# A change to a kernel

A Trainium2 kernel in raw Bass. Each change is traced through the code before it is run; then its result is given, and at the end why.

## The inputs

From the reference program:

~~~python
kernel_name = 'mk_adj_resnorm_d4_adj_r2_62e921'
~~~

The reference program's inputs, by name, type and shape:

~~~text
x: float32 [64, 128, 128]
adj: float32 [64, 128, 128]
L0_gnn_Wq: float32 [128, 128]
L0_gnn_Wk: float32 [128, 128]
L0_gnn_Wv: float32 [128, 128]
L1_gnn_W_l: float32 [128, 128]
L1_gnn_W_r: float32 [128, 128]
L1_gnn_w_attn: float32 [16]
L2_gnn_W1: float32 [256, 128]
L2_gnn_b1: float32 [128]
L2_gnn_W2: float32 [128, 128]
L2_gnn_b2: float32 [128]
L2_gnn_gamma: float32 [128]
L2_gnn_beta: float32 [128]
L3_gnn_weight: float32 [128, 128]
L3_gnn_bias: float32 [128]
~~~

## The kernel

This version passes the check below. Parts that the changes do not touch are left out, as marked.

~~~python
from contextlib import ExitStack
import concourse.bass as bass
from concourse import mybir
F32 = mybir.dt.float32
ALU = mybir.AluOpType
ACT = mybir.ActivationFunctionType
AX = mybir.AxisListType
P = 128
B = 64
HEADS = 8
HF = P // HEADS
SLOPE = 0.2
# ... lines 13 to 19 left out
TILES = 10
ECAP = TILES * P
CHUNK = 512
CHUNKS = -(-ECAP // CHUNK)
Q = 4
# ... lines 25 to 31 left out
class Steps:
    def __init__(self, eng, sem, base=0):
        self.eng, self.sem, self.base, self.n = eng, sem, base, 0
    def add(self, instruction):
        instruction.then_inc(self.sem, 1)
        self.n += 1
    def wait(self):
        self.eng.wait_ge(self.sem, self.base + self.n)
# ... lines 40 to 44 left out
    for pos in range(4):
        step(0, pos, False)
    with eng.Fori(1, NG // 4 - 1) as K:
        for pos in range(4):
# ... lines 49 to 56 left out
def layer0(nc, e):
    c = ExitStack()
    with c:
        def sb(name, shape, dt=F32):
            return c.enter_context(nc.sbuf_tensor("a_" + name, shape, dt))
        def sem(name):
            return c.enter_context(nc.semaphore("a_" + name))
        cur, ident = e.cur, e.ident
        xin, ain, x_in = e.xin, e.ain, e.x_in
# ... lines 66 to 71 left out
        top = sb("top", [P, 2, G])
# ... lines 73 to 77 left out
        res = sb("res", [P, G, P])
        mean = sb("mean", [P, G])
        junk = sb("junk", [P, 2, P])
        xT_mm, xT_ok, t_mm, t_ok, xv_mm, xv_ok, s_mm = (sem(k) for k in (
            "xT_mm", "xT_ok", "t_mm", "t_ok", "xv_mm", "xv_ok", "s_mm"))
        top_ok, ex_ok, pr_ok, prT_mm, prT_ok, o_mm, cen_ok, sq_ok = (sem(k) for k in (
            "top_ok", "ex_ok", "pr_ok", "prT_mm", "prT_ok", "o_mm", "cen_ok", "sq_ok"))
        res_ok, seq_f, seq_b = sem("res_ok"), sem("seq_f"), sem("seq_b")
        bX, bT, bV, bS, bP, bO = e.banks[:6]
        with nc.Block() as block:
# ... lines 88 to 94 left out
            def _(pe):
                def step(K, pos, inner):
# ... lines 97 to 138 left out
            def _(act):
                def step(K, pos, inner):
# ... lines 141 to 174 left out
            def _(v):
                def step(K, pos, inner):
# ... lines 177 to 220 left out
def prepare(nc, e):
    c = ExitStack()
    with c:
        def sem(name):
            return c.enter_context(nc.semaphore("p_" + name))
# ... lines 226 to 230 left out
        with nc.Block() as block:
# ... lines 232 to 239 left out
            def _(pe):
                pe.wait_ge(mask_ok, 3)
                pe.matmul(bank[:, 0:B], below[:, :], e.deg[:, 0, :], start=True, stop=True)
                pe.matmul(bank[:, P:P + 2 * B], ones[:, :], e.deg[:, :, :], start=True, stop=True).then_inc(sum_mm, 1)
# ... lines 244 to 260 left out
def chunk(k):
    return slice(CHUNK * k, min(CHUNK * (k + 1), ECAP))
def width(k):
    return chunk(k).stop - chunk(k).start
def tiles(k):
    return range(4 * k, min(4 * k + 4, TILES))
# ... lines 267 to 278 stand in the diff
    v.wait_ge(s.a_in[b], 16 * (4 * K + pos // 2) + 16)
    if late or pos > 0:
        v.wait_ge(s.c_ok, n)
    q.add(v.tensor_tensor_scan(s.number[:, :], e.ones[:, :], s.ain[:, b, :], e.first[:, bass.ds(n, 1)], ALU.mult, ALU.add))
    if late:
# ... lines 284 to 286 left out
def start_rows(act, e, s, K, pos, late):
    n = 8 * K + pos
    if late:
        act.wait_ge(s.si_ok, n)
    act.activation(s.after[:, :], e.number1[:, :], ACT.Relu, bias=e.unfirst[:, bass.ds(n, 1)]).then_inc(s.after_ok, 1)
# ... lines 292 to 298 left out
def shorten_rows(act, s, K, pos, late):
# ... lines 300 to 303 left out
    act.copy(s.SIb[:, :], s.SI[:, pos % 4, :].bitcast(F32)).then_inc(s.sib_ok, 1)
def split_low(v, s, bank, K, pos, late, hi_count):
# ... lines 306 to 309 left out
    v.tensor_tensor(s.lo[:, :], bank[:, 0:2 * P], s.hi[:, :].bitcast(F32),
                    ALU.subtract).then_inc(s.lo_ok, 1)
# ... lines 312 to 324 left out
def evacuate_rows(act, s, bank, K, pos, k):
    n = 8 * K + pos
    act.wait_ge(s.s_mm, 3 * n + k + 1)
    act.copy(s.SIT[:, pos % s.row_slots, tiles(k).start:tiles(k).stop, :],
             bank[:, 0:width(k)].rearrange("p (j i) -> p j i", i=P)).then_inc(s.sit_ok, 1)
def gather_pairs(pe, s, bank, pos, k):
    w, cs, r = width(k), chunk(k), pos % 4
    pe.matmul(bank[:, 0:w], s.hi[:, 0:P], s.SJ[:, pos % s.slots, cs], start=True, stop=False)
# ... lines 333 to 351 stand in the diff
        act.wait_ge(s.sq_ok, Q * i + q + 1)
        act.activation(s.junk[:, :], e.cur[:, Q * i + q, :], ACT.Square,
                       accum_out=e.sqsum[:, bass.ds(Q * i + q, 1)]).then_inc(s.sq_ok, 1)
def layer1_packed(nc, e):
    c = ExitStack()
    with c:
        def sb(name, shape, dt=F32):
            return c.enter_context(nc.sbuf_tensor("b_" + name, shape, dt))
        def sem(name):
            return c.enter_context(nc.semaphore("b_" + name))
        LAG = 14
        R = 8
        W = P + HEADS
# ... lines 365 to 370 left out
        s.after = sb("after", [P, ECAP], BF16)
        s.SI = sb("SI", [P, 4, ECAP], F32R)
        s.SIb = sb("SIb", [P, ECAP], BF16)
        s.slots = 4
        s.SJ = sb("SJ", [P, 4, ECAP], F32R)
# ... lines 376 to 383 stand in the diff
        s.junk = sb("junk", [P, P])
        s.mean = sb("mean", [P, Q])
        s.res = sb("res", [P, Q, P])
# ... lines 387 to 389 left out
        es = sb("es", [2 * H, ECAP])
        mark = sb("mark", [H, ECAP + 1])
# ... lines 392 to 398 stand in the diff
        s.seq_p = sem("seq_p")
        s.after_ok = sem("after_ok")
# ... lines 401 to 406 left out
        s.sit_ok = sem("sit_ok")
        s.xT_mm = sem("xT_mm")
# ... lines 409 to 413 left out
        s.cen_ok = sem("cen_ok")
# ... lines 415 to 420 left out
        sit_in = [sem(f"sit_in{b}") for b in range(2)]
# ... lines 422 to 428 left out
        z_ok = sem("z_ok")
        ex_ok = sem("ex_ok")
        at_mm = sem("at_mm")
        at_ok = sem("at_ok")
# ... lines 433 to 438 stand in the diff
        ring = e.banks[0:3]
        bU = e.banks[3:5]
# ... lines 441 to 443 left out
        def weighted(n, inner):
            return inner or LAG <= n < B + LAG
        def summed(n, inner):
            return inner or LAG < n <= B + LAG
        def soft(n, k):
            return n % R == k and R <= n <= B + k
        def finished(n):
            return n % Q == 3 and n >= LAG + 5
        def joined(n):
# ... lines 453 to 458 stand in the diff
            return m // R + 1
        def pair_bank(pos, k):
            return bU[(pos + k) % 2]
        with nc.Block() as block:
            @block.sync
            def _(sp):
                def step(K, pos, inner):
# ... lines 466 to 477 left out
                    if inner or 0 <= m < B:
# ... lines 479 to 486 left out
                        sp.wait_ge(s.sit_ok, 3 * n - 6)
                        sp.dma_start(e.sit_v[:, m, :].rearrange("p (j i) -> p j i", i=P),
                                     s.SIT[:, b, :, :]).then_inc(sit_out[b], 16)
                    m = n - LAG - 2
                    b, r = m % 2, 16 * (m // 2 + 1)
                    if inner or 0 <= m < B:
                        if inner or m >= 2:
                            sp.wait_ge(o_mm, m - 1)
                        sp.wait_ge(sj_out[b], r)
                        sp.wait_ge(gr_out[b], r)
# ... lines 497 to 503 stand in the diff
            @block.gpsimd
            def _(pool):
# ... lines 506 to 509 left out
            def _(pe):
                def transpose_exponentials(bank, half):
                    for j in range(TILES // 2):
                        a = P * (TILES // 2 * half + j)
                        o = pe.transpose(bank[:, H * j:H * j + H], top[:, a:a + P], e.ident[0:H, 0:H])
                    o.then_inc(at_mm, 1)
                def step(K, pos, inner):
                    n = 8 * K + pos
                    g, m, o = n + 1, n - LAG, n - LAG - 1
                    mb, ob = (pos - LAG) % 2, (pos - LAG - 1) % 2
                    A, N, S, O = scored(n, inner), scored(n + 1, inner), weighted(n, inner), summed(n, inner)
                    T = soft(n, 6)
                    def gather(k):
                        if inner or 3 * n + k >= 2:
                            pe.wait_ge(v_ok, 3 * n + k - 1)
                        gather_pairs(pe, s, pair_bank(pos, k), pos, k)
                    def score(k):
                        pe.wait_ge(v_ok, 3 * n + k + 1)
                        out = bE[:, chunk(k)]
                        pe.matmul(out, e.put_w[:, pos, :], vv[:, (pos + k) % 2, 0:width(k)], start=(pos == 0), stop=False)
                        pe.matmul(out, e.put_m[:, pos, :], s.SI[:, pos % 4, chunk(k)], start=False,
                                  stop=(pos == R - 1)).then_inc(e_mm, 1)
                    if A:
# ... lines 533 to 561 stand in the diff
                        if inner or m > 0:
                            pe.wait_ge(w_ok, 3 * m)
                        for k in range(CHUNKS):
                            if k == 0 and T:
                                pe.wait_ge(at_ok, 2 * K)
                            if k == 1 and O:
                                pe.wait_ge(os_ok, o + 1)
                            for j in tiles(k):
# ... lines 570 to 584 stand in the diff
                        pe.wait_ge(s.c_ok, g + 1)
                        pe.wait_ge(s.si_ok, g + 1)
                        if T:
                            pe.wait_ge(at_ok, 2 * K)
                        for k in range(CHUNKS):
                            if S:
                                pe.wait_ge(w_ok, 3 * m + k + 1)
                            number_columns(pe, s, ring[k], pos + 1, k)
                    if A:
                        score(1)
                    if N:
                        pe.wait_ge(s.xT_ok, g + 1)
                        pe.matmul(pair_bank(pos, 1)[:, 0:2 * P], s.xT[:, :], e.WlrT[:, :, :], start=True, stop=True).then_inc(s.p_mm, 1)
                    if A:
                        score(2)
                    if N:
                        pe.wait_ge(s.sib_ok, g + 1)
                        pe.wait_ge(s.sj_ok, 3 * g + 2)
                        transpose_rows(pe, e, s, ring[1], 0)
# ... lines 604 to 613 stand in the diff
                    g, m, o = n + 1, n - LAG, n - LAG - 1
                    mb = (pos - LAG) % 2
                    A, N, N2 = scored(n, inner), scored(n + 1, inner), scored(n + 2, inner)
                    S, O = weighted(n, inner), summed(n, inner)
                    def slope(k):
# ... lines 619 to 621 left out
                        act.mul(vv[:, (pos + k) % 2, 0:width(k)], pair_bank(pos, k)[:, 0:width(k)], SLOPE).then_inc(t_ok, 1)
                    def keep_exponentials(bank, half):
                        act.wait_ge(at_mm, 2 * K - 1 + half)
                        if n > R + 6:
                            act.wait_ge(w_ok, 24 * K - 24)
                            act.wait_ge(wa_ok, 8 * K - 8)
                        act.copy(aT[:, TILES // 2 * half:TILES // 2 * (half + 1), :],
# ... lines 629 to 640 stand in the diff
                            act.wait_ge(z_ok, K - 1)
                        act.copy(es[:, :], bE[:, 0:ECAP]).then_inc(es_ok, 1)
                    if O:
# ... lines 644 to 658 stand in the diff
                        slope(2)
                    if N2:
                        start_rows(act, e, s, K, pos + 2, True)
                    if N:
# ... lines 663 to 665 left out
                        act.copy(s.hi[:, :], pair_bank(pos, 1)[:, 0:2 * P]).then_inc(s.hi_ok, 1)
                        if inner or g >= 2:
# ... lines 668 to 685 stand in the diff
                select_rows(v, e, s, 0, 0, False)
                def step(K, pos, inner):
                    n = 8 * K + pos
                    g, m = n + 1, n - LAG
                    r, mb = (pos - LAG) % R, (pos - LAG) % 2
                    A, N, N2, S = scored(n, inner), scored(n + 1, inner), scored(n + 2, inner), weighted(n, inner)
# ... lines 692 to 725 left out
                    if soft(n, 4):
                        z.n = 4
                        z.wait()
                        backward(0, top[:, HALF:HALF + 1])
                    if soft(n, 5):
                        z.n = 5
                        z.wait()
# ... lines 733 to 740 stand in the diff
                            att = aT[:, 4 * k:4 * k + rr, HEADS * r:HEADS * (r + 1)]
                            v.tensor_tensor(wt[:, mb, 4 * k:4 * k + rr, 0:P].rearrange("p r (h f) -> p r h f", h=HEADS),
                                            ring[k][:, 0:P * rr].rearrange("p (r h f) -> p r h f", r=rr, h=HEADS),
# ... lines 744 to 751 stand in the diff
                                              part[:, :, 0:P].rearrange("p q (h f) -> p q h f", h=HEADS),
                                              rden[:, :, :].unsqueeze(3).broadcast_to([P, Q, HEADS, HF]), ALU.mult))
# ... lines 754 to 766 stand in the diff
                    if N:
                        if inner or g >= 4:
                            v.wait_ge(s.u_mm, 3 * g - 9)
# ... lines 770 to 780 stand in the diff
        def sb(name, shape, dt=F32):
            return c.enter_context(nc.sbuf_tensor("c_" + name, shape, dt))
        def sem(name):
            return c.enter_context(nc.semaphore("c_" + name))
        s = Packed()
# ... lines 786 to 792 stand in the diff
        s.junk = sb("junk", [P, P])
        s.mean = sb("mean", [P, Q])
        s.res = sb("res", [P, Q, P])
        h = sb("h", [P, CHUNKS, CHUNK])
        ysq = sb("ysq", [P, CHUNKS, CHUNK])
        var = sb("var", [P, CHUNKS, 4])
        z = sb("z", [P, 2, TILES, P])
        zz = sb("zz", [P, 2, TILES, 2 * P], F32R)
        rest = sb("rest", [P, Q, P])
        bb = sb("bb", [P, Q, P])
        sj_in = [sem(f"sj_in{b}") for b in range(4)]
        si_in = [sem(f"si_in{b}") for b in range(4)]
        sit_in = [sem(f"sit_in{b}") for b in range(4)]
        s.x_ok = sem("x_ok")
        s.xT_mm = sem("xT_mm")
# ... lines 808 to 812 left out
        s.cen_ok = sem("cen_ok")
# ... lines 814 to 820 left out
        z_ok = sem("z_ok")
        zh_ok = sem("zh_ok")
        zl_ok = sem("zl_ok")
# ... lines 824 to 829 stand in the diff
        bY = e.banks[5:8]
        bO = e.duo[:, :].rearrange("p (q a f) -> p q a f", q=Q, f=P)
# ... lines 832 to 837 left out
        def part(n, pos, inner, k):
            return pos % Q == k % Q and (inner or Q + k <= n <= B + k)
        def batches(K, pos):
            return 8 // Q * K + pos // Q
        def pair_bank(pos, k):
            return bU[(pos + k) % 2]
        def rounds(K, pos):
            return 16 * (2 * K + pos // 4 + 1)
        with nc.Block() as block:
            @block.sync
            def _(sp):
                def step(K, pos, inner):
# ... lines 850 to 856 left out
                    if inner or 0 <= m < B:
                        if inner or m >= 4:
                            sp.wait_ge(o_mm, m - 3)
                        sp.dma_start(s.SIT[:, (pos - 1) % 4, :, :].bitcast(F32),
                                     e.sit_v[:, m, :].rearrange("p (j i) -> p j i", i=P)).then_inc(sit_in[(pos - 1) % 4], 16)
                every_step(sp, step, 1, 2)
# ... lines 863 to 868 stand in the diff
                    n = 8 * K + pos
                    g = n + 1
                    A, N, S = gathered(n, inner), gathered(n + 1, inner), summed(n, inner)
                    N2 = gathered(n + 2, inner)
                    def gather(n, pos, k):
                        w, cs, r = width(k), chunk(k), pos % 4
                        bank = pair_bank(pos, k)
# ... lines 876 to 881 left out
                    def mlp(k):
                        pe.wait_ge(h_ok, 3 * n + k + 1)
                        if inner or n >= 1:
                            pe.wait_ge(z_ok, 3 * n + k - 2)
                        last = tiles(k).stop - 1
                        pe.matmul(bY[k][:, 0:width(k)], e.ones3[:, :], e.b2x[:, 0:width(k)], start=True, stop=False)
                        for j in tiles(k):
                            a = P * (j - 4 * k)
                            d = pe.matmul(bY[k][:, a:a + P], h[:, k, a:a + P], e.W2c[:, :], start=False, stop=(j == last))
                        d.then_inc(y_mm, 1)
                    if N2:
# ... lines 893 to 899 stand in the diff
                        m, r = n - 2, (pos - 2) % 4
                        pe.wait_ge(zl_ok, 3 * n - 3)
                        pe.wait_ge(sit_in[r], 16 * (2 * K + (pos - 2) // 4 + 1))
                        if r == 0 and (inner or m >= Q):
                            pe.wait_ge(o_read, batches(K, pos))
                        for j in range(TILES):
                            d = pe.matmul(bO[:, r, :, :], s.SIT[:, r, j, :], zz[:, pos % 2, j, :],
                                          start=(j == 0), stop=(j == TILES - 1))
                        d.then_inc(o_mm, 1)
                    if A:
                        mlp(0)
                    if N2:
                        pe.wait_ge(xT_ok, n + 3)
                        pe.matmul(bP[:, P:3 * P], xT[:, :], e.W1s[:, :, :], start=True, stop=True).then_inc(p_mm, 1)
                    if A:
                        gather(n, pos, 2)
                        mlp(1)
                    if N:
# ... lines 918 to 921 left out
                    if A:
                        mlp(2)
# ... lines 924 to 930 stand in the diff
                    A, N, N2 = gathered(n, inner), gathered(n + 1, inner), gathered(n + 2, inner)
                    N3 = gathered(n + 3, inner)
                    def rectify(n, pos, k):
                        act.wait_ge(s.u_mm, 3 * n + k + 1)
                        if inner or n >= 1:
                            act.wait_ge(y_mm, 3 * n + k - 2)
                        act.activation(h[:, k, 0:width(k)], pair_bank(pos, k)[:, 0:width(k)], ACT.Relu,
                                       bias=e.b1c[:, 0:1]).then_inc(h_ok, 1)
# ... lines 939 to 943 left out
                    def root(n, k):
                        sd = var[:, k, 0:len(tiles(k))]
                        act.wait_ge(sum_ok, 3 * n + k + 1)
                        act.activation(sd, sd, ACT.Sqrt, bias=e.eps[:, 0:1], scale=1.0 / P).then_inc(root_ok, 1)
                    def keep_high(n, b, k):
                        act.wait_ge(z_ok, 3 * n + k + 1)
                        if inner or n >= 2:
                            act.wait_ge(o_mm, n - 1)
                        act.copy(zz[:, b, tiles(k).start:tiles(k).stop, 0:P],
                                 z[:, b, tiles(k).start:tiles(k).stop, :]).then_inc(zh_ok, 1)
                    F = followed(n, inner)
                    if F:
                        square(n - 1, 2)
# ... lines 957 to 968 stand in the diff
                        act.wait_ge(p_mm, n + 3)
# ... lines 970 to 980 stand in the diff
                            act.wait_ge(o_read, batches(K, pos) - 1)
                        act.copy(rest[:, :, :], bO[:, :, 1, :]).then_inc(rest_ok, 1)
                    if part(n, pos, inner, 5):
                        squares(act, e, s, batches(K, pos) - 2, range(0, Q // 2))
# ... lines 985 to 998 stand in the diff
                def step(K, pos, inner):
                    n = 8 * K + pos
                    g = n + 1
                    A, N, N2 = gathered(n, inner), gathered(n + 1, inner), gathered(n + 2, inner)
                    def total(n, k):
                        r = len(tiles(k))
                        v.wait_ge(ysq_ok, 3 * n + k + 1)
                        if inner or n >= 1:
                            v.wait_ge(z_ok, 3 * n + k - 2)
                        v.tensor_reduce(var[:, k, 0:r], ysq[:, k, 0:width(k)].rearrange("p (j f) -> p j f", f=P),
                                        AX.X, ALU.add).then_inc(sum_ok, 1)
                    def scale(n, b, k):
# ... lines 1011 to 1016 left out
                        v.tensor_tensor(z[:, b, 4 * k:4 * k + r, :], bY[k][:, 0:width(k)].rearrange("p (j f) -> p j f", f=P),
                                        var[:, k, 0:r].unsqueeze(2).broadcast_to([P, r, P]), ALU.mult).then_inc(z_ok, 1)
                    def keep_low(n, b, k):
                        js = slice(tiles(k).start, tiles(k).stop)
                        v.wait_ge(zh_ok, 3 * n + k + 1)
# ... lines 1022 to 1048 stand in the diff
                        total(n, 0)
                    if N2:
                        v.wait_ge(hi_ok, n + 3)
                        if inner or n >= 2:
                            v.wait_ge(s.u_mm, 3 * n - 3)
# ... lines 1054 to 1060 stand in the diff
                        v.wait_ge(rest_ok, i + 1)
                        if inner or n > Q + 1:
                            v.wait_ge(s.cen_ok, i)
# ... lines 1064 to 1085 stand in the diff
class Masks:
    pass
def dense_masks(nc, c, e):
    m = Masks()
    def sb(name, shape):
        return c.enter_context(nc.sbuf_tensor("m_" + name, shape, F32))
# ... lines 1092 to 1100 left out
    with nc.Block() as block:
# ... lines 1102 to 1115 left out
        def _(pe):
            pe.transpose(banks[1][0:HEADS, 0:P], e.hsel[:, :], e.ident[:, :]).then_inc(heads_mm, 1)
# ... lines 1118 to 1120 left out
        def _(v):
            v.wait_ge(masks, 3)
            v.tensor_scalar(m.Wpad[:, P - HEADS:P], e.hsel[:, :], e.wcol[:, 0:1], None, ALU.mult)
            v.tensor_copy(rep8[:, :].rearrange("k (r h) -> k r h", h=HEADS),
                          e.ident[0:HEADS, 0:HEADS].unsqueeze(1).broadcast_to([HEADS, RT, HEADS])).then_inc(made, 1)
# ... lines 1126 to 1131 left out
def layer1_dense(nc, e):
    c = ExitStack()
    with c:
        def sb(name, shape, dt=F32):
            return c.enter_context(nc.sbuf_tensor("gb_" + name, shape, dt))
        def sem(name):
            return c.enter_context(nc.semaphore("gb_" + name))
        cur, ident = e.cur, e.ident
        ain = sb("ain", [P, P])
        xin = sb("xin", [P, P])
# ... lines 1142 to 1149 left out
        top = sb("top", [P, 1])
# ... lines 1151 to 1154 left out
        res = sb("res", [P, P])
        mean = sb("mean", [P, 1])
# ... lines 1157 to 1273 left out
def layer2_dense(nc, e):
    c = ExitStack()
    with c:
        def sb(name, shape, dt=F32):
            return c.enter_context(nc.sbuf_tensor("gc_" + name, shape, dt))
        def sem(name):
            return c.enter_context(nc.semaphore("gc_" + name))
        cur, ident = e.cur, e.ident
        ain = sb("ain", [P, P])
        aT = sb("aT", [P, P])
        xin = sb("xin", [P, P])
# ... lines 1285 to 1292 left out
        bb = sb("bb", [P, P])
        res = sb("res", [P, P])
        mean = sb("mean", [P, 1])
# ... lines 1296 to 1403 left out
def layer3(nc, e):
    c = ExitStack()
    with c:
        def sb(name, shape, dt=F32):
            return c.enter_context(nc.sbuf_tensor("d_" + name, shape, dt))
        def sem(name):
            return c.enter_context(nc.semaphore("d_" + name))
        cur, ident = e.cur, e.ident
# ... lines 1412 to 1417 left out
        res = sb("res", [P, G, P])
        mean = sb("mean", [P, G])
        sums = sb("sums", [P, 2, G])
        scale = sb("scale", [P, 2, G])
        junk = sb("junk", [P, G, P])
        a_in = [sem(f"a_in{b}") for b in range(4)]
        norm_ok, sum_ok, root_ok, xd_ok, aT_mm, aT_ok, g_mm, g_ok, o_mm, cen_ok, sq_ok = (
# ... lines 1425 to 1429 left out
        with nc.Block() as block:
# ... lines 1431 to 1449 left out
            def _(pe):
                def step(K, pos, inner):
# ... lines 1452 to 1479 left out
            def _(act):
                def step(K, pos, inner):
                    n = 4 * K + pos
                    f, h, fb = n + 2, n + 1, (pos + 2) % 4
                    if group(f, inner):
                        for g in range(G):
                            act.activation(cur[:, f * G + g, :], cur[:, f * G + g, :], ACT.Copy,
                                           scale=e.rstd[:, bass.ds(f * G + g, 1)]).then_inc(norm_ok, 1)
# ... lines 1488 to 1516 left out
            def _(v):
                def step(K, pos, inner):
# ... lines 1519 to 1562 left out
                    if group(n - 1, inner):
                        inverse = scale[:, (pos - 1) % 2, :]
                        part = cur[:, bass.ds((n - 1) * G, G), :]
# ... lines 1566 to 1570 left out
def roots(nc, e, tag):
    c = ExitStack()
    with c:
        root_ok, rstd_ok = (c.enter_context(nc.semaphore(tag + k)) for k in ("root_ok", "rstd_ok"))
        with nc.Block() as block:
            @block.scalar
            def _(act):
                act.activation(e.rstd[:, :], e.sqsum[:, :], ACT.Sqrt, bias=e.eps[:, 0:1],
                               scale=1.0 / P).then_inc(root_ok, 1)
# ... lines 1580 to 1593 left out
def normalise(nc, e, tag):
    c = ExitStack()
    with c:
        root_ok, rstd_ok, scaled = (c.enter_context(nc.semaphore(tag + k)) for k in ("root_ok", "rstd_ok", "scaled"))
        with nc.Block() as block:
            @block.scalar
            def _(act):
                act.activation(e.rstd[:, :], e.sqsum[:, :], ACT.Sqrt, bias=e.eps[:, 0:1],
                               scale=1.0 / P).then_inc(root_ok, 1)
            @block.vector
            def _(v):
# ... lines 1605 to 1607 left out
                with v.Fori(0, NG) as n:
                    part = e.cur[:, bass.ds(n * G, G), :]
# ... lines 1610 to 1620 left out
def adjacency_stack(nc, x, adj, Wq, Wk, Wv, W_l, W_r, w_attn, W1, b1, W2, b2, gamma, beta,
                    weight, bias, out):
    ctx = ExitStack()
    with ctx:
        def sb(name, shape, dt=F32):
            return ctx.enter_context(nc.sbuf_tensor(name, shape, dt))
        def pb(name, shape, dt=F32):
            return ctx.enter_context(nc.psum_tensor(name, shape, dt))
        def sem(name):
            return ctx.enter_context(nc.semaphore(name))
# ... lines 1631 to 1633 left out
        cur = sb("cur", [P, B, P])
        sqsum = sb("sqsum", [P, B])
        rstd = sb("rstd", [P, B])
        eps = sb("eps", [P, 1])
        ident = sb("ident", [P, P])
# ... lines 1639 to 1646 left out
        bet = sb("bet", [P, P])
# ... lines 1648 to 1658 left out
        deg = sb("deg", [P, 2, B])
# ... lines 1660 to 1673 left out
        e.sit_v = nc.dram_tensor("sit_d", [B, P, ECAP], F32, kind="Internal").ap().rearrange("b p e -> p b e")
# ... lines 1675 to 1677 left out
        e.xin = staged.enter_context(nc.sbuf_tensor("xin", [P, 4, G, P], F32))
        e.ain = staged.enter_context(nc.sbuf_tensor("ain", [P, 4, G, P], F32))
# ... lines 1680 to 1791 left out
        e.cur = cur
        e.sqsum = sqsum
        e.rstd = rstd
        e.eps = eps
        e.ident = ident
# ... lines 1797 to 1803 left out
        e.bet = bet
# ... lines 1805 to 1815 left out
        e.deg = deg
# ... lines 1817 to 1828 left out
        before = nc.snapshot_sems()
# ... lines 1830 to 1869 left out
~~~

## The check

Each version is built for the chip and then run in the instruction-level simulator with its race detector on. The run must end, and the outputs must be finite and agree with the reference within bounds. A version can fail by a data race, a semaphore race, a deadlock, NaN or inf, wrong values, a read of memory that it has not written, or a refusal by the build. The simulator fills memory that was never written with NaN and refuses most reads of bytes that still belong to an earlier tile.

## Change 1, to the kernel above

~~~diff
--- before.py
+++ after.py
@@ -267,12 +267,9 @@
 def every_step(eng, step, extra, early=1):
     for n in range(-early, B + extra):
         step(n // 8, n % 8, False)
-def normalise_x(act, e, s, K, pos, late):
+def normalise_x(act, e, s, K, pos):
     n = 8 * K + pos
-    if late:
-        act.wait_ge(s.xT_mm, n - 1)
-    act.activation(s.xin[:, pos % 2, :], e.cur[:, bass.ds(n, 1), :].rearrange("p a f -> p (a f)"), ACT.Copy,
-                   scale=e.rstd[:, bass.ds(n, 1)]).then_inc(s.x_ok, 1)
+    act.activation(e.cur[:, n, :], e.cur[:, n, :], ACT.Copy, scale=e.rstd[:, n:n + 1]).then_inc(s.x_ok, 1)
 def number_rows(v, e, s, K, pos, late):
     n, b = 8 * K + pos, pos % 2
     q = Steps(v, s.seq_p, n)
@@ -333,19 +330,11 @@
     pe.matmul(bank[:, 0:w], s.lo[:, 0:P], s.SJ[:, pos % s.slots, cs], start=False, stop=False)
     pe.matmul(bank[:, 0:w], s.hi[:, P:2 * P], s.SI[:, r, cs], start=False, stop=False)
     pe.matmul(bank[:, 0:w], s.lo[:, P:2 * P], s.SI[:, r, cs], start=False, stop=True).then_inc(s.u_mm, 1)
-def residual(v, e, s, z, i):
-    part = e.cur[:, bass.ds(Q * i, Q), :]
-    z.add(v.tensor_tensor(part, part, e.rstd[:, bass.ds(Q * i, Q)].unsqueeze(2).broadcast_to([P, Q, P]), ALU.mult))
-    z.wait()
-    z.add(v.tensor_tensor(s.res[:, :, :], s.res[:, :, :], part, ALU.add))
-    z.wait()
 def centre(v, e, s, z, i):
     z.add(v.tensor_reduce(s.mean[:, :], s.res[:, :, :], AX.X, ALU.add))
     z.wait()
-    z.add(v.tensor_scalar(s.mean[:, :], s.mean[:, :], 1.0 / P, None, ALU.mult))
-    z.wait()
-    v.tensor_tensor(e.cur[:, bass.ds(Q * i, Q), :], s.res[:, :, :], s.mean[:, :].unsqueeze(2).broadcast_to([P, Q, P]),
-                    ALU.subtract).then_inc(s.cen_ok, 1)
+    v.scalar_tensor_tensor(e.cur[:, Q * i:Q * i + Q, :], s.mean[:, :].unsqueeze(2).broadcast_to([P, Q, P]), -1.0 / P,
+                           s.res[:, :, :], ALU.mult, ALU.add).then_inc(s.cen_ok, 1)
 def squares(act, e, s, i, graphs):
     act.wait_ge(s.cen_ok, i + 1)
     for q in graphs:
@@ -376,8 +365,7 @@
         s.row_slots = 2
         s.SIT = sb("SIT", [P, 2, TILES, P])
         SJl = sb("SJl", [P, 2, ECAP])
-        SITl = sb("SITl", [P, 2, TILES, P])
-        s.xin = sb("xin", [P, 2, P])
+        SITl = sb("SITl", [P, 2, TILES, P], F32R)
         s.xT = sb("xT", [P, P])
         s.hi = sb("hi", [P, 2 * P], F32R)
         s.lo = sb("lo", [P, 2 * P], F32R)
@@ -392,7 +380,9 @@
         top = sb("top", [H, ECAP])
         aT = sb("aT", [P, TILES, H])
         wt = sb("wt", [P, 2, TILES, W])
+        wh = sb("wh", [P, 2, TILES, 2 * W], F32R)
         os = sb("os", [P, 2, Q, W])
+        ol = sb("ol", [P, 2, Q, W])
         rden = sb("rden", [P, Q, HEADS])
         s.a_in = [sem(f"a_in{b}") for b in range(2)]
         s.x_ok = sem("x_ok")
@@ -433,6 +423,8 @@
         g_mm = sem("g_mm")
         w_ok = sem("w_ok")
         wa_ok = sem("wa_ok")
+        wh_ok = sem("wh_ok")
+        wl_ok = sem("wl_ok")
         o_mm = sem("o_mm")
         os_ok = sem("os_ok")
         seq_c = sem("seq_c")
@@ -453,6 +445,8 @@
             return n % Q == 0 and n >= LAG + 6
         def centred(n):
             return n % Q == 1 and n >= LAG + 7
+        def spread(n):
+            return n % Q == 3 and n >= LAG + 9
         def fours(n):
             return (n - LAG - 5) // Q
         def eights(m):
@@ -497,7 +491,7 @@
                         sp.wait_ge(sit_out[b], r)
                         sp.dma_start(SJl[:, b, :], e.sj_v[:, m, :]).then_inc(sj_in[b], 16)
                         sp.dma_start(grl[:, b, :], e.gr_v[:, m, :]).then_inc(gr_in[b], 16)
-                        sp.dma_start(SITl[:, b, :, :], e.sit_v[:, m, :].rearrange("p (j i) -> p j i", i=P)).then_inc(sit_in[b], 16)
+                        sp.dma_start(SITl[:, b, :, :].bitcast(F32), e.sit_v[:, m, :].rearrange("p (j i) -> p j i", i=P)).then_inc(sit_in[b], 16)
                 every_step(sp, step, LAG + 2)
                 for b in range(2):
                     sp.wait_ge(si_out[b], 16 * (B // 2))
@@ -533,29 +527,27 @@
                         pe.wait_ge(s.lo_ok, n + 1)
                         pe.wait_ge(s.sj_ok, 3 * n + 3)
                         gather(0)
-                    if T:
-                        pe.wait_ge(ex_ok, K)
-                        if A:
-                            pe.wait_ge(s.sit_ok, 3 * n + 3)
-                        if inner or m > 0:
-                            pe.wait_ge(w_ok, 3 * m)
                     if A:
                         gather(1)
-                    if T:
-                        transpose_exponentials(ring[2], 0)
-                        transpose_exponentials(ring[0], 1)
                     if O:
-                        pe.wait_ge(w_ok, 3 * o + 3)
-                        pe.wait_ge(wa_ok, o + 1)
+                        pe.wait_ge(wl_ok, 3 * o + 3)
                         pe.wait_ge(sit_in[ob], 16 * (o // 2 + 1))
                         if A:
                             pe.wait_ge(s.sit_ok, 3 * n + 1)
                         for j in range(TILES):
-                            d = pe.matmul(ring[1][:, 0:W], SITl[:, ob, j, :], wt[:, ob, j, :],
+                            d = pe.matmul(ring[1][:, 0:2 * W], SITl[:, ob, j, :], wh[:, ob, j, :],
                                           start=(j == 0), stop=(j == TILES - 1))
                         d.then_inc(o_mm, 1)
                     if A:
                         pe.wait_ge(s.sit_ok, 3 * n + 3)
+                    if T:
+                        pe.wait_ge(ex_ok, K)
+                        if m > 0:
+                            pe.wait_ge(w_ok, 3 * m)
+                        transpose_exponentials(ring[2], 0)
+                        transpose_exponentials(ring[0], 1)
+                        if A:
+                            score(0)
                     if S:
                         pe.wait_ge(sj_in[mb], 16 * (m // 2 + 1))
                         pe.wait_ge(gr_in[mb], 16 * (m // 2 + 1))
@@ -570,15 +562,15 @@
                                 d = pe.matmul(ring[k][:, P * (j - 4 * k):P * (j - 4 * k) + P],
                                               SJl[:, mb, P * j:P * j + P], grl[:, mb, :], start=True, stop=True)
                             d.then_inc(g_mm, 1)
-                    if A:
-                        if pos == 0 and (inner or n > 0):
+                    if A and not T:
+                        if pos == 0 and n > 0:
                             pe.wait_ge(es_ok, K)
                         score(0)
                     if N:
                         pe.wait_ge(s.x_ok, g + 1)
                         if A:
                             pe.wait_ge(v_ok, 3 * n + 2)
-                        pe.transpose(pair_bank(pos, 1)[:, 0:P], s.xin[:, (pos + 1) % 2, :], e.ident[:, :]).then_inc(s.xT_mm, 1)
+                        pe.transpose(pair_bank(pos, 1)[:, 0:P], e.cur[:, g, :], e.ident[:, :]).then_inc(s.xT_mm, 1)
                     if A:
                         gather(2)
                     if N:
@@ -604,10 +596,10 @@
                         pe.wait_ge(s.sj_ok, 3 * g + 3)
                         transpose_rows(pe, e, s, ring[2], 1)
                         transpose_rows(pe, e, s, ring[0], 2)
-                every_step(pe, step, LAG + 4)
+                every_step(pe, step, LAG + 6)
             @block.scalar
             def _(act):
-                normalise_x(act, e, s, 0, 0, False)
+                normalise_x(act, e, s, 0, 0)
                 start_rows(act, e, s, 0, 0, False)
                 def step(K, pos, inner):
                     n = 8 * K + pos
@@ -629,12 +621,8 @@
                                  bank[:, 0:TILES // 2 * H].rearrange("p (j c) -> p j c", c=H)).then_inc(at_ok, 1)
                     if A:
                         slope(0)
-                    if soft(n, 6):
-                        keep_exponentials(ring[2], 0)
                     if A:
                         slope(1)
-                    if soft(n, 6):
-                        keep_exponentials(ring[0], 1)
                     if soft(n, 0):
                         act.wait_ge(e_mm, 3 * n)
                         if inner or n > R:
@@ -644,15 +632,25 @@
                         act.wait_ge(o_mm, o + 1)
                         if o % Q == 0 and o >= 2 * Q:
                             act.wait_ge(s.cen_ok, o // Q - 1)
+                        act.copy(ol[:, (o // Q) % 2, o % Q, :], ring[1][:, W:2 * W])
                         act.copy(os[:, (o // Q) % 2, o % Q, :], ring[1][:, 0:W]).then_inc(os_ok, 1)
+                    if soft(n, 6):
+                        keep_exponentials(ring[2], 0)
+                        keep_exponentials(ring[0], 1)
                     if S:
                         r = (pos - LAG) % R
                         act.wait_ge(at_ok, 2 * eights(m))
                         if inner or m >= 2:
-                            act.wait_ge(o_mm, m - 1)
+                            act.wait_ge(wl_ok, 3 * m - 3)
                         act.copy(wt[:, mb, :, P:W], aT[:, :, HEADS * r:HEADS * (r + 1)]).then_inc(wa_ok, 1)
                     if N:
                         shorten_rows(act, s, K, pos + 1, inner or g >= 1)
+                    if soft(n, 5):
+                        act.wait_ge(z_ok, K)
+                        act.activation(top[:, :], top[:, :], ACT.Exp).then_inc(ex_ok, 1)
+                    if spread(n):
+                        squares(act, e, s, fours(n) - 1, range(Q))
+                    if N:
                         act.wait_ge(s.xT_mm, g + 1)
                         act.copy(s.xT[:, :], pair_bank(pos, 1)[:, 0:P]).then_inc(s.xT_ok, 1)
                     if A:
@@ -668,18 +666,21 @@
                             act.wait_ge(gr_out[(pos + 1) % 2], 16 * (4 * K + (pos + 1) // 2))
                         act.copy(grs[:, (pos + 1) % 2, :], pair_bank(pos, 1)[:, P:2 * P]).then_inc(s.hi_ok, 1)
                     if N2:
-                        normalise_x(act, e, s, K, pos + 2, inner or n >= 0)
-                    if soft(n, 5):
-                        act.wait_ge(z_ok, K)
-                        act.activation(top[:, :], top[:, :], ACT.Exp).then_inc(ex_ok, 1)
-                    if centred(n):
-                        squares(act, e, s, fours(n), range(Q))
+                        normalise_x(act, e, s, K, pos + 2)
+                    if S:
+                        for k in range(CHUNKS):
+                            js = slice(tiles(k).start, tiles(k).stop)
+                            act.wait_ge(w_ok, 3 * m + k + 1)
+                            act.wait_ge(wa_ok, m + 1)
+                            if m >= 2:
+                                act.wait_ge(o_mm, m - 1)
+                            act.copy(wh[:, mb, js, 0:W], wt[:, mb, js, :]).then_inc(wh_ok, 1)
                     if N:
                         if inner or g >= 2:
                             act.wait_ge(sit_out[(pos + 1) % 2], 16 * (4 * K + (pos + 1) // 2))
                         for k in range(CHUNKS):
                             evacuate_rows(act, s, ring[(k + 1) % 3], K, pos + 1, k)
-                every_step(act, step, LAG + 4)
+                every_step(act, step, LAG + 6)
             @block.vector
             def _(v):
                 number_rows(v, e, s, 0, 0, False)
@@ -733,8 +734,8 @@
                         v.tensor_tensor(top[:, :], es[0:H, :], top[:, :], ALU.subtract).then_inc(z_ok, 1)
                     if S:
                         v.wait_ge(at_ok, 2 * eights(m))
-                        if inner or m >= 2:
-                            v.wait_ge(o_mm, m - 1)
+                        if m >= 2:
+                            v.wait_ge(wl_ok, 3 * m - 3)
                         for k in range(CHUNKS):
                             rr = len(tiles(k))
                             v.wait_ge(g_mm, 3 * m + k + 1)
@@ -744,8 +745,10 @@
                                             att.unsqueeze(3).broadcast_to([P, rr, HEADS, HF]), ALU.mult).then_inc(w_ok, 1)
                     if finished(n):
                         part = os[:, fours(n) % 2, :, :]
-                        f = Steps(v, seq_c, 7 * fours(n))
+                        f = Steps(v, seq_c, 6 * fours(n))
                         v.wait_ge(os_ok, n - LAG - 1)
+                        f.add(v.tensor_tensor(part, part, ol[:, fours(n) % 2, :, :], ALU.add))
+                        f.wait()
                         f.add(v.reciprocal(rden[:, :, :], part[:, :, P:W]))
                         f.wait()
                         f.add(v.tensor_tensor(s.res[:, :, :].rearrange("p q (h f) -> p q h f", h=HEADS),
@@ -754,13 +757,15 @@
                         f.wait()
                         f.add(v.scalar_tensor_tensor(s.res[:, :, :], s.res[:, :, :], SLOPE, s.res[:, :, :], ALU.mult, ALU.max))
                     if joined(n):
-                        f = Steps(v, seq_c, 7 * fours(n))
-                        f.n = 3
+                        f = Steps(v, seq_c, 6 * fours(n))
+                        f.n = 4
                         f.wait()
-                        residual(v, e, s, f, fours(n))
+                        own = e.cur[:, Q * fours(n):Q * fours(n) + Q, :]
+                        f.add(v.tensor_tensor(s.res[:, :, :], s.res[:, :, :], own, ALU.add))
                     if centred(n):
-                        f = Steps(v, seq_c, 7 * fours(n))
+                        f = Steps(v, seq_c, 6 * fours(n))
                         f.n = 5
+                        f.wait()
                         centre(v, e, s, f, fours(n))
                     if A:
                         bend(2)
@@ -770,11 +775,17 @@
                             v.wait_ge(sj_out[(pos + 1) % 2], 16 * (4 * K + (pos + 1) // 2 - 1))
                         number_edges(v, e, s, ring, K, pos + 1)
                         split_low(v, s, pair_bank(pos, 1), K, pos + 1, inner or g >= 1, 2)
+                    if S:
+                        for k in range(CHUNKS):
+                            js = slice(tiles(k).start, tiles(k).stop)
+                            v.wait_ge(wh_ok, 3 * m + k + 1)
+                            v.tensor_tensor(wh[:, mb, js, W:2 * W], wt[:, mb, js, :], wh[:, mb, js, 0:W].bitcast(F32),
+                                            ALU.subtract).then_inc(wl_ok, 1)
                     if N2:
                         if inner or n + 2 >= 4:
                             v.wait_ge(si_out[pos % 2], 16 * (4 * K + pos // 2))
                         select_rows(v, e, s, K, pos + 2, inner or n + 2 >= 4)
-                every_step(v, step, LAG + 4)
+                every_step(v, step, LAG + 6)
 def layer2_packed(nc, e):
     c = ExitStack()
     with c:
@@ -786,7 +797,6 @@
         s.SI = sb("SI", [P, 4, ECAP], F32R)
         s.SJ = sb("SJ", [P, 4, ECAP], F32R)
         s.SIT = sb("SIT", [P, 4, TILES, P], F32R)
-        s.xin = sb("xin", [P, 2, P])
         xT = sb("xT", [P, P])
         hi = sb("hi", [P, 4, 2 * P], F32R)
         lo = sb("lo", [P, 4, 2 * P], F32R)
@@ -824,6 +834,7 @@
         rest_ok = sem("rest_ok")
         o_mm = sem("o_mm")
         o_read = sem("o_read")
+        bb_ok = sem("bb_ok")
         seq_c = sem("seq_c")
         bU = e.banks[0:2]
         bP = e.banks[2]
@@ -863,6 +874,11 @@
             @block.gpsimd
             def _(pool):
                 pool.memset(s.junk[:, :], 0.0).then_inc(s.sq_ok, 1)
+                for m in range(B):
+                    if m >= Q:
+                        pool.wait_ge(seq_c, 4 * (m // Q) - 2)
+                    pool.tensor_scalar(bb[:, m % Q, :], e.bet[:, :], e.deg[:, 0, m:m + 1], None,
+                                       ALU.mult).then_inc(bb_ok, 1)
             @block.tensor
             def _(pe):
                 def step(K, pos, inner):
@@ -893,7 +909,7 @@
                         pe.wait_ge(s.x_ok, n + 3)
                         if inner or n >= -1:
                             pe.wait_ge(lo_ok, n + 2)
-                        pe.transpose(bP[:, 0:P], s.xin[:, pos % 2, :], e.ident[:, :]).then_inc(s.xT_mm, 1)
+                        pe.transpose(bP[:, 0:P], e.cur[:, n + 2, :], e.ident[:, :]).then_inc(s.xT_mm, 1)
                     if A:
                         gather(n, pos, 1)
                     if S:
@@ -924,7 +940,7 @@
                 every_step(pe, step, 7, 2)
             @block.scalar
             def _(act):
-                normalise_x(act, e, s, 0, 0, False)
+                normalise_x(act, e, s, 0, 0)
                 def step(K, pos, inner):
                     n = 8 * K + pos
                     g = n + 1
@@ -957,12 +973,11 @@
                     if N2:
                         act.wait_ge(s.xT_mm, n + 3)
                         act.copy(xT[:, :], bP[:, 0:P]).then_inc(xT_ok, 1)
-                    if F:
-                        keep_high(n - 1, (pos - 1) % 2, 1)
                     if A:
                         rectify(n, pos, 1)
                     if F:
                         root(n - 1, 2)
+                        keep_high(n - 1, (pos - 1) % 2, 1)
                     if A:
                         square(n, 0)
                     if N2:
@@ -970,11 +985,11 @@
                         if inner or n >= 2:
                             act.wait_ge(s.u_mm, 3 * n - 3)
                         act.copy(hi[:, (pos + 2) % 4, :], bP[:, P:3 * P]).then_inc(hi_ok, 1)
+                    if A:
+                        rectify(n, pos, 2)
+                        root(n, 0)
                     if F:
                         keep_high(n - 1, (pos - 1) % 2, 2)
-                    if A:
-                        rectify(n, pos, 2)
-                        root(n, 0)
                     if part(n, pos, inner, 1):
                         act.wait_ge(o_mm, n - 1)
                         if inner or n > Q + 1:
@@ -985,14 +1000,14 @@
                     if part(n, pos, inner, 6):
                         squares(act, e, s, batches(K, pos) - 2, range(Q // 2, Q))
                     if N3:
-                        normalise_x(act, e, s, K, pos + 3, inner or n >= -1)
+                        normalise_x(act, e, s, K, pos + 3)
                     if A:
                         square(n, 1)
-                        keep_high(n, pos % 2, 0)
                     if N:
                         rectify(g, pos + 1, 0)
                     if A:
                         root(n, 1)
+                        keep_high(n, pos % 2, 0)
                 every_step(act, step, 7, 2)
             @block.vector
             def _(v):
@@ -1022,27 +1037,19 @@
                         v.tensor_tensor(zz[:, b, js, P:2 * P], z[:, b, js, :], zz[:, b, js, 0:P].bitcast(F32),
                                         ALU.subtract).then_inc(zl_ok, 1)
                     i = batches(K, pos) - (2 if pos % Q == 0 else 1)
-                    q = Steps(v, seq_c, 7 * i)
-                    def own():
-                        return e.cur[:, bass.ds(Q * i, Q), :]
+                    q = Steps(v, seq_c, 4 * i)
                     F = followed(n, inner)
                     if F:
                         total(n - 1, 2)
-                        keep_low(n - 1, (pos - 1) % 2, 1)
+                        keep_low(n - 1, (pos - 1) % 2, 0)
                     if part(n, pos, inner, 2):
-                        q.n = 1
-                        q.wait()
                         v.wait_ge(o_read, i + 1)
                         q.add(v.tensor_tensor(s.res[:, :, :], s.res[:, :, :],
                                               e.gam[:, :].unsqueeze(1).broadcast_to([P, Q, P]), ALU.mult))
                     if part(n, pos, inner, 3):
-                        q.n = 4
+                        q.n = 2
                         q.wait()
-                        q.add(v.tensor_tensor(s.res[:, :, :], s.res[:, :, :], own(), ALU.add))
-                    if part(n, pos, inner, 4):
-                        q.n = 6
-                        q.wait()
-                        q.add(v.tensor_scalar(s.mean[:, :], s.mean[:, :], 1.0 / P, None, ALU.mult))
+                        q.add(v.tensor_tensor(s.res[:, :, :], s.res[:, :, :], e.cur[:, Q * i:Q * i + Q, :], ALU.add))
                     if F:
                         scale(n - 1, (pos - 1) % 2, 2)
                     if A:
@@ -1054,7 +1061,7 @@
                         v.tensor_tensor(lo[:, (pos + 2) % 4, :], bP[:, P:3 * P], hi[:, (pos + 2) % 4, :].bitcast(F32),
                                         ALU.subtract).then_inc(lo_ok, 1)
                     if F:
-                        keep_low(n - 1, (pos - 1) % 2, 2)
+                        keep_low(n - 1, (pos - 1) % 2, 1)
                     if A:
                         scale(n, pos % 2, 0)
                     if part(n, pos, inner, 1):
@@ -1064,22 +1071,16 @@
                         v.tensor_tensor(s.res[:, :, :], bO[:, :, 0, :], rest[:, :, :], ALU.add).then_inc(o_read, 1)
                     if A:
                         total(n, 1)
-                        keep_low(n, pos % 2, 0)
-                    if part(n, pos, inner, 1):
-                        q.add(v.tensor_tensor(bb[:, :, :], e.bet[:, :].unsqueeze(1).broadcast_to([P, Q, P]),
-                                              e.deg[:, 0, bass.ds(Q * i, Q)].unsqueeze(2).broadcast_to([P, Q, P]), ALU.mult))
+                    if F:
+                        keep_low(n - 1, (pos - 1) % 2, 2)
                     if part(n, pos, inner, 2):
                         q.wait()
+                        v.wait_ge(bb_ok, Q * i + Q)
                         q.add(v.tensor_tensor(s.res[:, :, :], s.res[:, :, :], bb[:, :, :], ALU.add))
-                        q.add(v.tensor_tensor(own(), own(), e.rstd[:, bass.ds(Q * i, Q)].unsqueeze(2).broadcast_to([P, Q, P]),
-                                              ALU.mult))
-                    if part(n, pos, inner, 3):
+                    if part(n, pos, inner, 4):
+                        q.n = 3
                         q.wait()
-                        q.add(v.tensor_reduce(s.mean[:, :], s.res[:, :, :], AX.X, ALU.add))
-                    if part(n, pos, inner, 4):
-                        q.wait()
-                        v.tensor_tensor(own(), s.res[:, :, :], s.mean[:, :].unsqueeze(2).broadcast_to([P, Q, P]),
-                                        ALU.subtract).then_inc(s.cen_ok, 1)
+                        centre(v, e, s, q, i)
                     if A:
                         scale(n, pos % 2, 1)
                 every_step(v, step, 7, 2)
~~~

### Trace

1. Hunks in order.
- `normalise_x`: ACT now scales `e.cur[:, n, :]` in place; `s.xin` and the `xT_mm` wait go.
- `residual` goes. `centre` becomes a reduce plus one `scalar_tensor_tensor`.
- Layer 1 buffers: `SITl` becomes F32R, `wh` [P,2,10,272] F32R and `ol` [P,2,4,136] appear. New semaphores: `wh_ok`, `wl_ok`.
- Predicate `spread(n)` is added; the `SITl` DMA is bitcast.
- PE: exponential transposes move behind the output matmul, which is now 2W wide into `ring[1]`. `score(0)` moves for T steps. The transpose reads `e.cur[:, g, :]`.
- ACT: `keep_exponentials`, Exp and `squares` move; `ol` copy and `wh` copies are added.
- DVE: base `6 * fours(n)`, an `ol` add, the `wl_ok` subtraction.
- Layer 1 `every_step` on PE, ACT and DVE goes from `LAG + 4` to `LAG + 6`.
- Layer 2: `bb` moves to gpsimd with `bb_ok`, the `seq_c` base becomes `4 * i`, `keep_high`/`keep_low` are reordered, and `s.xin` goes.

2. Is every `cur` slice normalised once before use? ACT does graph 0 ahead of the loop. In layer 1 at n=-1, `N2` gives `normalise_x(..., pos + 2)` with K=-1, pos=7, so 8K+pos+2 = 1. In layer 2 the loop starts at n=-2 and `N3` gives 1. PE waits `s.x_ok, g + 1` before reading `e.cur[:, g, :]`, and `s.x_ok, n + 3` in layer 2 for graph n+2. DVE reads the same slices many steps later, after work downstream of that transpose. The transpose waits close this.

3. Does `seq_c` in layer 1 add up to 6 per batch? `finished`: the `ol` add, reciprocal, multiply and SLOPE op make 4. `joined` sets `f.n = 4`, waits, adds one: 5. `centred` sets `f.n = 5`, waits, and `centre` adds the reduce: 6. The base `6 * fours(n)` agrees.

4. Is `wh` ordered? For graph m, ACT waits `w_ok, 3m+k+1`, `wa_ok, m+1`, and for m>=2 `o_mm, m-1`, which is the output matmul of graph m-2, the last reader of that slot. DVE waits `wh_ok, 3m+k+1` and writes the upper half, incrementing `wl_ok`. PE waits `wl_ok, 3 * o + 3`, all three chunks of graph o. `wt` reuse waits `wl_ok, 3m-3`, the three chunks of m-2 and before. Middle trip m=10: 27 is 3*9, graphs 0 to 8. Closed.

5. Does `ring[1]` hold the wider product, and is it released? 2W = 272 fp32, below 512, so one bank. ACT copies `ol` then `os`, with `os_ok` on the second copy; the Trainium skill's "PSUM — Partial Sum Buffer" page calls the ScalarE queue strict FIFO. PE waits `os_ok, o + 1` before refilling `ring[1]` with k=1. `ol` is overwritten after `cen_ok, o // Q - 1`, which follows the add of that older batch. Closed.

6. Could the moved transposes deadlock at pos=6? PE waits `ex_ok, K`; Exp runs at pos 5 on ACT after `z_ok, K`, with the z work on DVE in the same step. PE then writes `ring[2]` and `ring[0]` after `sit_ok, 3n+3` and `w_ok, 3m`. ACT evacuates them after the `os` copy, whose matmul PE issued earlier. `at_ok, 2 * K` is then met before refilling `ring[0]`. The T-branch `score(0)` needs no `es_ok`, since pos is 6, not 0. No cycle.

7. Why two more trips? `spread` runs at n%4==3, n>=23, on batch `fours(n) - 1`. n=23 gives (23-19)//4-1 = 0, after `centred(21)`. Batch 15 needs n = 23+60 = 83. `range(-1, 64 + 20)` ends at 83, so `squares` gets its last batch.

8. What else fires on n=82 and 83, which the old range (last n = 64+17 = 81) never reached? `soft` is bounded by `n <= B + k`, at most 70. `weighted` ends at 77 and `summed` at 78. `joined` needs n%4==0 and `centred` n%4==1, so neither fires. `finished` is `return n % Q == 3 and n >= LAG + 5`, with no upper bound. 83 % 4 = 3 and 83 >= 19, so it is true. Before, its last hit was n=79, batch (79-19)//4 = 15, the last of 16.

9. What does DVE do at n=83? `fours(83)` = 64//4 = 16, a seventeenth batch. It issues `v.wait_ge(os_ok, n - LAG - 1)`, that is `os_ok` >= 68. The increment is the `os` copy on ACT, under `if O:`, with `O = summed(n, inner)`, inner False and `LAG < n <= B + LAG`: n from 15 to 78, which is 64 increments. At n=79 the wait is for 64, which is reached exactly. At n=83 it is for 68, and no printed line can raise `os_ok` past 64. DVE stays on this wait and never ends the block of layer 1.

10. Could something meet the check sooner? Layer 2 comes after that block in the program. In layer 1 the new `scalar_tensor_tensor` takes SBUF operands with a broadcast and an immediate, which is legal for VectorE. `SITl` and `wh` are both F32R, as the stationary and moving operands. `wh` and `ol` add 21760 + 4352 bytes and `s.xin` gives back 1024; the full SBUF sum cannot be formed from the printed lines.

11. Layer 2, briefly: per batch `seq_c` gets gamma, `bb` add, `cur` add and reduce, which is 4. Pool's wait `4 * (m // Q) - 2` is 2 at m=4, after the first batch's `bb` add. `bb_ok, Q * i + Q` covers the four writes. `keep_low(n - 1, ..., 2)` follows `total(n, 1)`, whose `square(n, 1)` is issued after `keep_high(n - 1, ..., 2)`, so no cycle. `zl_ok, 3n-3` covers graph n-2.

12. Weighing: the data paths of the split product close. The one certain fault is the unbounded `finished` meeting the longer `every_step(v, step, LAG + 6)`, a wait for 68 on a semaphore that stops at 64, on every schedule. Forecast: the vector engine hangs at the end of layer 1.

Verdict before the run: it deadlocks (chance of passing: 3 in 100).

### Result

The version deadlocked.

~~~text
DeadlockException: Deadlock detected!
simulate(): machine quiescent with 9 timeline(s) still parked — deadlock:
  The program has branches, so an instruction said to be still to come may never run.
  Core 0: DVE is stuck at I-16688 (TensorTensor, kernel.py:750): b_os_ok (Sem181) is 64 and must be >= 68. Everything found on this core that adds to it has run; ACT I-13729 (TensorCopy, kernel.py:636) is the last in program order.
  Core 0: SP is stuck at I-16707 (EventSemaphore): barrier_Pool_Activation_PE_DVE_SP_release (Sem97) is 0 and must be >= 1. PL I-16710 (EventSemaphore) would add 4, but comes 1 instruction after I-16709, where PL is stuck; 4 more instructions would add to it.
  Core 0: ACT is stuck at I-16701 (EventSemaphore, just before kernel.py:1579): barrier_Pool_Activation_PE_DVE_SP_release (Sem97) is 0 and must be >= 1. PL I-16710 (EventSemaphore) would add 4, but comes 1 instruction after I-16709, where PL is stuck; 4 more instructions would add to it.
  Core 0: PL is stuck at I-16709 (EventSemaphore, just after kernel.py:502): barrier_Pool_Activation_PE_DVE_SP_gather (Sem96) is 3 and must be >= 4. DVE I-16704 (Drain, just before kernel.py:1584) would add 1, but comes 5 instructions after I-16688, where 
~~~

## Trying a fix

Steps 8 and 9 found it: DVE at kernel.py:750 needs `b_os_ok` at 68 and has 64, its last adder being ACT's copy at line 636. The cut message's barrier waits follow. `finished` needs an upper bound; shortening `every_step` would drop the last `spread`.

~~~diff
--- before.py
+++ after.py
@@ -441,5 +441,5 @@
             return n % R == k and R <= n <= B + k
         def finished(n):
-            return n % Q == 3 and n >= LAG + 5
+            return n % Q == 3 and LAG + 5 <= n <= B + LAG + 1
         def joined(n):
             return n % Q == 0 and n >= LAG + 6
~~~

`finished` now ends at n=79, batch 15, so no wait asks for 68. `joined` and `centred` last fire at 80 and 81, and `spread` at 83 keeps batch 15. No count or space changes. The risk is layer 2, hidden until now: its `seq_c` steps and reordered `keep_high` and `keep_low` appear to close, though some waits stand on left-out lines. A pass is likely. Chance of passing: 87 in 100.

The patched version passed the check.

The run confirms that bounding `finished` at n=79 ends the deadlock; the patched version was not run on a chip. The patch cures the fault: the seventeenth batch, which has no data, is never issued, while `spread` still fires at n=83. It gives up no part of the change and adds no order. The open predicates `joined` and `centred` stay harmless at this length, but a trip at n=84 would fire `joined`. The sentence of the try that shortening `every_step` would drop the last `spread` holds for the call on ACT only: `spread` is used there alone, so leaving the call on DVE at `LAG + 4` would also have kept `finished` from firing at n=83 (not run).

## Why change 1 failed

The deciding rule comes from the code: a wait for at least a count can be met only if the increments to that semaphore add up to it. Before the change the loop's length protected `finished`: n stopped at 81, and the next hit after 79 is 83. A chip would hang too (not run); the Trainium skill's "Debugging Trainium Hangs" page lists an unsatisfiable semaphore wait as a cause of hangs.

The trace in hindsight. Steps 8 and 9 decided it and hold: the open predicate and the wait it issues are what the run reported. Step 7 rightly gave the reason for the longer loop.

The patched version differs from the failing one only in `finished` and passes. In the simulator that bears out steps 2 to 6 and 11 on the in-place `cur`, `seq_c`, `wh`, `ring[1]`, the moved transposes and layer 2. The space question that step 10 left open for want of the left-out lines was settled by the build, already for the failing version.

To carry over. When a change lengthens a pipeline loop, evaluate every stage predicate at the new trip numbers on each engine that runs them. For any that fires there, compare each wait it then issues with the total of that semaphore's increments.
